# Pairwise products computed two samples per matmul, with new PSUM block layout, evacuation copies and pair extraction

A Trainium2 kernel in raw Bass, reviewed for correctness before it was run.

## The reference

~~~python
import numpy as np
import jax
import jax.numpy as jnp
def _softmax(x, axis=-1):
    return jax.nn.softmax(x, axis=axis)
def _gelu(x):
    return jax.nn.gelu(x, approximate=True)
def _silu(x):
    return jax.nn.silu(x)
def _sigmoid(x):
    return jax.nn.sigmoid(x)
def _layernorm(x, axis=-1, eps=1e-05):
    m = jnp.mean(x, axis=axis, keepdims=True)
    v = jnp.var(x, axis=axis, keepdims=True)
    return (x - m) / jnp.sqrt(v + eps)
def _scatter_add(tgt, idx, src, axis=0):
    return tgt.at[idx].add(src)
def _segment_sum(src, seg, n):
    return jax.ops.segment_sum(src, seg, n)
kernel_name = 'mk_dlrm_tower_d1_rec_r8_8e6c21'
def setup_inputs(seed: int=0):
    np.random.seed(seed)
    _w = jnp.asarray
    def _rec_inputs():
        import jax
        import jax.numpy as jnp
        _tk = jax.random.key(seed)
        ids = jnp.stack([jax.random.randint(jax.random.fold_in(_tk, 200 + f), (2048,), 0, v, jnp.int32) for f, v in enumerate([12500, 1250, 12500, 125000, 12500, 12500, 1000, 1250, 1250, 1000, 1250, 12500, 1250, 12500, 12500, 1000, 1000, 1000, 1000, 12500, 1000, 1250, 1000, 1250, 1250, 1000])], axis=1)
        tbl_0 = 0.05 * jax.random.normal(jax.random.fold_in(_tk, 500 + 0), (12500, 128), jnp.float32)
        tbl_1 = 0.05 * jax.random.normal(jax.random.fold_in(_tk, 500 + 1), (1250, 128), jnp.float32)
        tbl_2 = 0.05 * jax.random.normal(jax.random.fold_in(_tk, 500 + 2), (12500, 128), jnp.float32)
        tbl_3 = 0.05 * jax.random.normal(jax.random.fold_in(_tk, 500 + 3), (125000, 128), jnp.float32)
        tbl_4 = 0.05 * jax.random.normal(jax.random.fold_in(_tk, 500 + 4), (12500, 128), jnp.float32)
        tbl_5 = 0.05 * jax.random.normal(jax.random.fold_in(_tk, 500 + 5), (12500, 128), jnp.float32)
        tbl_6 = 0.05 * jax.random.normal(jax.random.fold_in(_tk, 500 + 6), (1000, 128), jnp.float32)
        tbl_7 = 0.05 * jax.random.normal(jax.random.fold_in(_tk, 500 + 7), (1250, 128), jnp.float32)
        tbl_8 = 0.05 * jax.random.normal(jax.random.fold_in(_tk, 500 + 8), (1250, 128), jnp.float32)
        tbl_9 = 0.05 * jax.random.normal(jax.random.fold_in(_tk, 500 + 9), (1000, 128), jnp.float32)
        tbl_10 = 0.05 * jax.random.normal(jax.random.fold_in(_tk, 500 + 10), (1250, 128), jnp.float32)
        tbl_11 = 0.05 * jax.random.normal(jax.random.fold_in(_tk, 500 + 11), (12500, 128), jnp.float32)
        tbl_12 = 0.05 * jax.random.normal(jax.random.fold_in(_tk, 500 + 12), (1250, 128), jnp.float32)
        tbl_13 = 0.05 * jax.random.normal(jax.random.fold_in(_tk, 500 + 13), (12500, 128), jnp.float32)
        tbl_14 = 0.05 * jax.random.normal(jax.random.fold_in(_tk, 500 + 14), (12500, 128), jnp.float32)
        tbl_15 = 0.05 * jax.random.normal(jax.random.fold_in(_tk, 500 + 15), (1000, 128), jnp.float32)
        tbl_16 = 0.05 * jax.random.normal(jax.random.fold_in(_tk, 500 + 16), (1000, 128), jnp.float32)
        tbl_17 = 0.05 * jax.random.normal(jax.random.fold_in(_tk, 500 + 17), (1000, 128), jnp.float32)
        tbl_18 = 0.05 * jax.random.normal(jax.random.fold_in(_tk, 500 + 18), (1000, 128), jnp.float32)
        tbl_19 = 0.05 * jax.random.normal(jax.random.fold_in(_tk, 500 + 19), (12500, 128), jnp.float32)
        tbl_20 = 0.05 * jax.random.normal(jax.random.fold_in(_tk, 500 + 20), (1000, 128), jnp.float32)
        tbl_21 = 0.05 * jax.random.normal(jax.random.fold_in(_tk, 500 + 21), (1250, 128), jnp.float32)
        tbl_22 = 0.05 * jax.random.normal(jax.random.fold_in(_tk, 500 + 22), (1000, 128), jnp.float32)
        tbl_23 = 0.05 * jax.random.normal(jax.random.fold_in(_tk, 500 + 23), (1250, 128), jnp.float32)
        tbl_24 = 0.05 * jax.random.normal(jax.random.fold_in(_tk, 500 + 24), (1250, 128), jnp.float32)
        tbl_25 = 0.05 * jax.random.normal(jax.random.fold_in(_tk, 500 + 25), (1000, 128), jnp.float32)
        _rk = jax.random.fold_in(_tk, 7)
        r_dense_features = -0.000520686 + 1.00062 * jax.random.normal(jax.random.fold_in(_rk, 101), (2048, 128), jnp.float32)
        W_top1 = 0.0405887 * jax.random.normal(jax.random.fold_in(_tk, 801), (607, 512), jnp.float32)
        W_top2 = 0.0441942 * jax.random.normal(jax.random.fold_in(_tk, 802), (512, 256), jnp.float32)
        W_top3 = 0.0625 * jax.random.normal(jax.random.fold_in(_tk, 803), (256, 1), jnp.float32)
        b_top1 = jnp.zeros((512,), jnp.float32)
        b_top2 = jnp.zeros((256,), jnp.float32)
        return (r_dense_features, ids, tbl_0, tbl_1, tbl_2, tbl_3, tbl_4, tbl_5, tbl_6, tbl_7, tbl_8, tbl_9, tbl_10, tbl_11, tbl_12, tbl_13, tbl_14, tbl_15, tbl_16, tbl_17, tbl_18, tbl_19, tbl_20, tbl_21, tbl_22, tbl_23, tbl_24, tbl_25, W_top1, b_top1, W_top2, b_top2, W_top3)
    r_dense_features, ids, tbl_0, tbl_1, tbl_2, tbl_3, tbl_4, tbl_5, tbl_6, tbl_7, tbl_8, tbl_9, tbl_10, tbl_11, tbl_12, tbl_13, tbl_14, tbl_15, tbl_16, tbl_17, tbl_18, tbl_19, tbl_20, tbl_21, tbl_22, tbl_23, tbl_24, tbl_25, W_top1, b_top1, W_top2, b_top2, W_top3 = _rec_inputs()
    def _L0_rec_setup():
        import jax, jax.numpy as jnp
        import numpy as np
        B, F, D = (2048, 26, 128)
        key = jax.random.key(seed)
        k1, k2 = jax.random.split(key)
        dense_features = jax.random.normal(k1, (B, D), dtype=jnp.float32)
        sparse_values = jax.random.normal(k2, (B, F, D), dtype=jnp.float32)
        return {'dense_features': dense_features, 'sparse_values': sparse_values}
    _L0_rec_all = _L0_rec_setup()
    _L0_rec_in = {k: v for k, v in _L0_rec_all.items() if k in ()}
    del _L0_rec_all
    return {'r_dense_features': r_dense_features, 'ids': ids, 'tbl_0': tbl_0, 'tbl_1': tbl_1, 'tbl_2': tbl_2, 'tbl_3': tbl_3, 'tbl_4': tbl_4, 'tbl_5': tbl_5, 'tbl_6': tbl_6, 'tbl_7': tbl_7, 'tbl_8': tbl_8, 'tbl_9': tbl_9, 'tbl_10': tbl_10, 'tbl_11': tbl_11, 'tbl_12': tbl_12, 'tbl_13': tbl_13, 'tbl_14': tbl_14, 'tbl_15': tbl_15, 'tbl_16': tbl_16, 'tbl_17': tbl_17, 'tbl_18': tbl_18, 'tbl_19': tbl_19, 'tbl_20': tbl_20, 'tbl_21': tbl_21, 'tbl_22': tbl_22, 'tbl_23': tbl_23, 'tbl_24': tbl_24, 'tbl_25': tbl_25, 'W_top1': W_top1, 'b_top1': b_top1, 'W_top2': W_top2, 'b_top2': b_top2, 'W_top3': W_top3}
def reference(r_dense_features, ids, tbl_0, tbl_1, tbl_2, tbl_3, tbl_4, tbl_5, tbl_6, tbl_7, tbl_8, tbl_9, tbl_10, tbl_11, tbl_12, tbl_13, tbl_14, tbl_15, tbl_16, tbl_17, tbl_18, tbl_19, tbl_20, tbl_21, tbl_22, tbl_23, tbl_24, tbl_25, W_top1, b_top1, W_top2, b_top2, W_top3):
    import jax
    import jax.numpy as jnp
    def _L0_rec_ref(dense_features, sparse_values):
        import jax, jax.numpy as jnp
        import numpy as np
        B, F, D = (2048, 26, 128)
        sd = jnp.einsum('bfd,bd->bf', sparse_values, dense_features)
        ss = jnp.einsum('bfd,bgd->bfg', sparse_values, sparse_values)
        iu, ju = jnp.triu_indices(F, k=1)
        pairs = ss[:, iu, ju]
        return jnp.concatenate([dense_features, sd, pairs], axis=1)
    e = jnp.stack([tbl_0[ids[:, 0]], tbl_1[ids[:, 1]], tbl_2[ids[:, 2]], tbl_3[ids[:, 3]], tbl_4[ids[:, 4]], tbl_5[ids[:, 5]], tbl_6[ids[:, 6]], tbl_7[ids[:, 7]], tbl_8[ids[:, 8]], tbl_9[ids[:, 9]], tbl_10[ids[:, 10]], tbl_11[ids[:, 11]], tbl_12[ids[:, 12]], tbl_13[ids[:, 13]], tbl_14[ids[:, 14]], tbl_15[ids[:, 15]], tbl_16[ids[:, 16]], tbl_17[ids[:, 17]], tbl_18[ids[:, 18]], tbl_19[ids[:, 19]], tbl_20[ids[:, 20]], tbl_21[ids[:, 21]], tbl_22[ids[:, 22]], tbl_23[ids[:, 23]], tbl_24[ids[:, 24]], tbl_25[ids[:, 25]]], axis=1)
    z = _L0_rec_ref(r_dense_features, e)
    z = z.reshape(z.shape[0], -1)
    h = jnp.concatenate([z, r_dense_features], axis=1)
    h = jnp.maximum(h @ W_top1 + b_top1, 0.0)
    h = jnp.maximum(h @ W_top2 + b_top2, 0.0)
    y = h @ W_top3
    return y
_drawn_inputs = setup_inputs
def setup_inputs(seed=0):
    import zlib
    import numpy as np
    out = dict(_drawn_inputs(seed))
    spreads = {'b_top1': (0.0, 0.1), 'b_top2': (0.0, 0.1)}
    factors = {}
    for name, (base, spread) in spreads.items():
        noise = np.random.default_rng([zlib.crc32(name.encode()), seed]).standard_normal(out[name].shape)
        drawn = base * np.exp(spread * noise) if base else spread * noise
        out[name] = jnp.asarray(drawn.astype(out[name].dtype))
    for name, factor in factors.items():
        out[name] = (out[name] * factor).astype(out[name].dtype)
    return out
~~~

## The kernel before

This version passed the check below.

~~~python
from contextlib import ExitStack
import concourse.bass as bass
from concourse import mybir
F32 = mybir.dt.float32
F32R = mybir.dt.float32r
I32 = mybir.dt.int32
ALU = mybir.AluOpType
ACT = mybir.ActivationFunctionType
P = 128
LOOKED_UP = (6, 9, 15, 16, 17, 18, 20)
GATHERED = tuple(f for f in range(26) if f not in LOOKED_UP)
FEATURES = 1 + len(GATHERED) + len(LOOKED_UP)
ROWS = 1 + len(GATHERED)
LOOKUPS = len(LOOKED_UP)
PAIRS = FEATURES * (FEATURES - 1) // 2
LATER = FEATURES - 1
BANK = 512
TILES = 4
CHUNK = TILES * P
GROUP = 4
GROUPS = P // GROUP
TALL = GROUP * FEATURES
WIDE = GROUP * LATER
QUAD = 32
ACROSS = (GROUP - 1) * QUAD + QUAD - 4
TURN = BANK // P
TURNS = -(-ROWS // TURN)
UNIT_BANKS = 2
PER_BANK = BANK // WIDE
UNIT = UNIT_BANKS * PER_BANK
UNITS = GROUPS // UNIT
COLS_TURNS = -(-LATER // TURN)
K_PAIRS = 3
PK = PAIRS // K_PAIRS
K1 = 1 + K_PAIRS
K_ROWS = 8
HOTS = LOOKUPS * K_ROWS
H1_SLOTS = 2
HOT_SLOTS = 4
ID_SLOTS = 2
BLOCKS = {
    ("unit", 2, 0): 4, ("unit", 2, 1): 4, ("unit", 2, 2): 4, ("unit", 2, 3): 4,
    ("unit", 3, 0): 4, ("unit", 3, 1): 4, ("unit", 3, 2): 4, ("unit", 3, 3): 4,
    ("columns", 6): 4, ("pairs", 2): 4,
    ("layer1", 0): 4, ("layer1", 1): 4, ("layer1", 2): 4, ("layer1", 3): 4,
}
FIRST_HOTS = ("unit", 1, 2)
LATE = 4
assert sum(BLOCKS.values()) == HOTS and sum(n for step, n in BLOCKS.items() if step[0] == "unit") == LATE * K_ROWS
STEPS = ([("unit", t, u) for t in range(TILES) for u in range(UNITS)] + [("columns", g) for g in range(COLS_TURNS)]
         + [("pairs", k) for k in range(K_PAIRS)] + [("layer1", n) for n in range(4)])
LAYER2_AFTER = ((), (0,), (), (1, 2))
DMA = 16
def offset(row):
    return row * FEATURES - row * (row + 1) // 2
def turn_range(g):
    return g * TURN, min((g + 1) * TURN, ROWS)
def turns_before(u, awaited):
    if awaited and u >= UNITS - 1:
        return range(TURNS - 1, TURNS - 1 + (u == UNITS))
    return range(-(-u * TURNS // UNITS), min(-(-(u + 1) * TURNS // UNITS), TURNS))
def blocks_before(step):
    return sum(BLOCKS.get(before, 0) for before in STEPS[:STEPS.index(step)])
def blocks_after(*step):
    return range(blocks_before(step), blocks_before(step) + BLOCKS.get(step, 0))
def hots_after(*step):
    ahead = [min(n + HOT_SLOTS, HOTS) for n in (blocks_before(step), blocks_before(step) + BLOCKS.get(step, 0))]
    if STEPS.index(step) <= STEPS.index(FIRST_HOTS):
        return range(ahead[1] if step == FIRST_HOTS else 0)
    return range(ahead[0], ahead[1])
def dlrm_tower(nc, dense, ids, ids_t, tables, w1, b1, w2, b2, w3, out):
    B, D = dense.shape
    H1, H2 = w1.shape[1], w2.shape[1]
    N1, N2 = H1 // P, H2 // P
    chunks = B // CHUNK
    RK = tables[LOOKED_UP[0]].shape[0] // K_ROWS
    assert D == P and PK * K_PAIRS == PAIRS and B % CHUNK == 0
    assert all(tables[f].shape[0] == RK * K_ROWS for f in LOOKED_UP) and K_ROWS % HOT_SLOTS == 0
    first_pair, dense_again = D, D + PAIRS
    ALL_TURNS, ALL_UNITS = TILES * TURNS, TILES * UNITS
    COLS_STEPS = (-(-COLS_TURNS // 2), COLS_TURNS // 2)
    with ExitStack() as ctx:
        def sb(name, shape, dt=F32):
            return ctx.enter_context(nc.sbuf_tensor(name, shape, dt))
        def sem(name):
            return ctx.enter_context(nc.semaphore(name))
        ident = sb("ident", [P, P])
        w1_hi = sb("w1_hi", [P, K1, H1], F32R)
        w1_lo = sb("w1_lo", [P, K1, H1], F32R)
        w2_hi = sb("w2_hi", [P, N1, H2], F32R)
        w2_lo = sb("w2_lo", [P, N1, H2], F32R)
        w3_sb = sb("w3_sb", [P, N2])
        b1_sb = sb("b1_sb", [P, N1])
        b2_sb = sb("b2_sb", [P, N2])
        table_hi = sb("table_hi", [RK, LOOKUPS, K_ROWS, D], F32R)
        table_lo = sb("table_lo", [RK, LOOKUPS, K_ROWS, D], F32R)
        row_number = sb("row_number", [RK, K_ROWS])
        row_number_int = sb("row_number_int", [RK, K_ROWS], I32)
        index = sb("index", [P, TILES, 26], I32)
        rows = sb("rows", [P, TILES, ROWS, D])
        turned = sb("turned", [P, 2, GROUPS, TALL])
        table_ids = sb("table_ids", [RK, ID_SLOTS, CHUNK], I32)
        one_hot = sb("one_hot", [RK, HOT_SLOTS, CHUNK], F32R)
        looked_up = sb("looked_up", [P, LOOKUPS, CHUNK])
        input_hi = sb("input_hi", [P, K1, CHUNK], F32R)
        input_lo = sb("input_lo", [P, K1, CHUNK], F32R)
        gram = sb("gram", [P, TILES * GROUPS, LATER])
        h1_hi = sb("h1_hi", [P, H1_SLOTS, CHUNK], F32R)
        h1_lo = sb("h1_lo", [P, H1_SLOTS, CHUNK], F32R)
        h2 = sb("h2", [P, N2, CHUNK])
        pairs = turned[:, (TILES - 1) % 2].rearrange("p i f -> p (i f)")[:, 0:GROUP * PAIRS].rearrange("p (q f) -> p q f", q=GROUP)
        h1_whole = gram[:].rearrange("p a f -> p (a f)")[:, 0:N1 * CHUNK].rearrange("p (n b) -> p n b", n=N1)
        y = h2[0:1, 0, :]
        raw = [room[0:RK, n * K_ROWS * D:(n + 1) * K_ROWS * D]
               for room in (turned[:].rearrange("p a i f -> p (a i f)"), h2[:].rearrange("p n b -> p (n b)"))
               for n in range(room.shape[1] // (K_ROWS * D))][0:LOOKUPS]
        w1_raw = gram[:].rearrange("p a f -> p (a f)")[:, 0:(K1 + 1) * H1].rearrange("p (k n) -> p k n", k=K1 + 1)
        w2_raw = looked_up[:, LOOKUPS - 2:LOOKUPS].rearrange("p s b -> p (s b)")
        assert N1 * H2 == 2 * CHUNK
        turn_bank = [ctx.enter_context(nc.psum_tensor(f"turn_bank{i}", [P, TURN, P], F32)) for i in range(2)]
        gram_bank = [ctx.enter_context(nc.psum_tensor(f"gram_bank{i}", [P, UNIT_BANKS, BANK], F32)) for i in range(2)]
        late_bank = [ctx.enter_context(nc.psum_tensor(f"late_bank{i}", [P, BANK], F32)) for i in range(2)]
        ident_made = sem("ident_made")
        numbers_made = sem("numbers_made")
        numbers_ready = sem("numbers_ready")
        weights_loaded = sem("weights_loaded")
        table_loaded = [sem(f"table_loaded{s}") for s in range(LOOKUPS)]
        hi_made = sem("hi_made")
        lo_made = sem("lo_made")
        w1_merged = sem("w1_merged")
        w1_hi_made = sem("w1_hi_made")
        w1_lo_made = sem("w1_lo_made")
        w2_hi_made = sem("w2_hi_made")
        w2_lo_made = sem("w2_lo_made")
        index_loaded = [sem(f"index_loaded{t}") for t in range(TILES)]
        dense_loaded = [sem(f"dense_loaded{t}") for t in range(TILES)]
        ids_loaded = [sem(f"ids_loaded{s}") for s in range(LOOKUPS)]
        gathers_begun = sem("gathers_begun")
        gathered = [[sem(f"gathered{t}_{g}") for g in range(TURNS)] for t in range(TILES)]
        one_hot_made = sem("one_hot_made")
        one_hot_used = sem("one_hot_used")
        found_copied = sem("found_copied")
        found_placed = sem("found_placed")
        rows_turned = sem("rows_turned")
        rows_copied = sem("rows_copied")
        gram_done = sem("gram_done")
        gaps_cleared = sem("gaps_cleared")
        gram_copied = [sem(f"gram_copied{i}") for i in range(2)]
        cols_turned = sem("cols_turned")
        cols_copied = [sem(f"cols_copied{i}") for i in range(2)]
        pairs_turned = sem("pairs_turned")
        pairs_hi_made = sem("pairs_hi_made")
        pairs_split = sem("pairs_split")
        dense_hi_made = sem("dense_hi_made")
        dense_split = sem("dense_split")
        h1_summed = sem("h1_summed")
        h1_made = sem("h1_made")
        h1_hi_made = sem("h1_hi_made")
        h1_split = sem("h1_split")
        h1_used = sem("h1_used")
        h2_summed = sem("h2_summed")
        h2_made = sem("h2_made")
        y_summed = sem("y_summed")
        y_copied = sem("y_copied")
        stored = sem("stored")
        w1_rows = w1[first_pair:first_pair + PAIRS, :].rearrange("(k p) n -> p k n", p=PK)
        weight_loads = [
            (w1_raw[:, 0, :], w1[0:D, :]),
            (w1_raw[0:PK, 1:K1, :], w1_rows),
            (w1_raw[:, K1, :], w1[dense_again:dense_again + D, :]),
            (w2_raw.rearrange("p (k n) -> p k n", k=N1), w2.rearrange("(k p) n -> p k n", p=P)),
            (w3_sb[:], w3),
            (b1_sb[:], b1),
            (b2_sb[:], b2),
        ]
        index_tiles = ids.rearrange("(n p) f -> n p f", p=P)
        dense_tiles = dense.rearrange("(n p) d -> n p d", p=P)
        free_bank = [gram_bank[i][:, b, :] for b in range(UNIT_BANKS) for i in range(2)]
        whole_turn_bank = [turn_bank[i][:].rearrange("p f b -> p (f b)") for i in range(2)]
        cols_bank = [*whole_turn_bank, *free_bank, whole_turn_bank[0]]
        pairs_bank = free_bank[0:K_PAIRS]
        h1_bank = [late_bank[n % 2][:] for n in range(N1)]
        h2_bank = [free_bank[K_PAIRS], free_bank[0]]
        y_bank = late_bank[0][0:1, :]
        assert len(cols_bank) == COLS_TURNS and len(h2_bank) == N2 and len(LAYER2_AFTER) == N1
        def copy_products(engine, c, n):
            mine = int(engine is nc.scalar)
            copy = nc.scalar.copy if mine else nc.vector.tensor_copy
            engine.wait_ge(gram_done, c * ALL_UNITS + n + 1)
            of = gram_bank[mine][0:ACROSS, 0, 0:UNIT * LATER].rearrange("p (k f) -> p k f", k=UNIT)
            copy(gram[0:ACROSS, n * UNIT:(n + 1) * UNIT, :], of).then_inc(gram_copied[mine], 1)
        def copy_cols(engine, c, g):
            copy = nc.scalar.copy if g % 2 else nc.vector.tensor_copy
            if g < 2:
                engine.wait_ge(dense_split, (c + 2) * TILES)
            engine.wait_ge(cols_turned, c * COLS_TURNS + g + 1)
            for i in range(g * TURN, min((g + 1) * TURN, LATER)):
                of = cols_bank[g][:, i % TURN * P:(i % TURN + 1) * P].rearrange("p (q f) -> p q f", q=GROUP)
                last = copy(pairs[:, :, offset(i):offset(i + 1)], of[:, :, i + 1:FEATURES])
            last.then_inc(cols_copied[g % 2], 1)
        def found_bank(s):
            return late_bank[s % 2][:] if s < LATE else whole_turn_bank[(s + 1) % 2]
        def height(k):
            return P if k == 0 else PK
        block = ctx.enter_context(nc.Block())
        @block.sync
        def _(sp):
            def load_tile(c, t):
                sp.wait_ge(rows_copied, c * ALL_TURNS + (t + 1) * TURNS)
                of = bass.ds(c * TILES + t, 1)
                sp.dma_start(index[:, t, :], index_tiles[of].rearrange("n p f -> p (n f)")).then_inc(index_loaded[t], DMA)
                sp.dma_start(rows[:, t, 0, :], dense_tiles[of].rearrange("n p d -> p (n d)")).then_inc(dense_loaded[t], DMA)
            def load_ids(c, s):
                if s >= ID_SLOTS:
                    sp.wait_ge(one_hot_made, c * HOTS + (s - ID_SLOTS + 1) * K_ROWS)
                sp.dma_start(table_ids[:, s % ID_SLOTS, :],
                             ids_t[LOOKED_UP[s], bass.ds(c * CHUNK, CHUNK)].partition_broadcast(RK)).then_inc(ids_loaded[s], DMA)
            def store(c):
                sp.wait_ge(y_copied, c + 2)
                sp.dma_start(out[bass.ds(c * CHUNK, CHUNK), :].rearrange("b n -> n b"), y).then_inc(stored, DMA)
            load_tile(0, 0)
            for s in range(LOOKUPS):
                sp.dma_start(raw[s], tables[LOOKED_UP[s]].rearrange("(p k) d -> p (k d)", k=K_ROWS)).then_inc(table_loaded[s], DMA)
                if s < ID_SLOTS:
                    load_ids(0, s)
                if s == 2:
                    load_tile(0, 1)
            load_ids(0, ID_SLOTS)
            for to, of in weight_loads:
                sp.dma_start(to, of).then_inc(weights_loaded, DMA)
            for s in range(ID_SLOTS + 1, LOOKUPS):
                load_ids(0, s)
            for t in range(2, TILES):
                load_tile(0, t)
            with sp.Fori(1, chunks) as c:
                load_tile(c, 0)
                sp.wait_ge(one_hot_made, c * HOTS)
                for s in range(ID_SLOTS):
                    load_ids(c, s)
                load_tile(c, 1)
                load_tile(c, 2)
                load_ids(c, ID_SLOTS)
                load_tile(c, 3)
                for s in range(ID_SLOTS + 1, LOOKUPS):
                    load_ids(c, s)
                store(c - 1)
            store(chunks - 1)
            sp.wait_ge(stored, (chunks + 1) * DMA)
        @block.gpsimd
        def _(pool):
            pool.memset(ident[:], 0.0).then_inc(ident_made, 1)
            pool.iota(row_number_int[:], pattern=[[1, K_ROWS]], base=0, channel_multiplier=K_ROWS).then_inc(numbers_made, 1)
            pool.wait_ge(ident_made, 1)
            pool.affine_select(out=ident[:], in_=ident[:], compare_op=ALU.not_equal, fill=1.0, base=0,
                               pattern=[[-1, P]], channel_multiplier=1).then_inc(ident_made, 1)
            with pool.Fori(0, chunks) as c:
                for t in range(TILES):
                    pool.wait_ge(index_loaded[t], (c + 1) * DMA)
                    pool.sem_inc(gathers_begun, 1)
                    for n, f in enumerate(GATHERED):
                        pool.indirect_dma_start(
                            out=rows[:, t, n + 1, :], out_offset=None, in_=tables[f],
                            in_offset=bass.IndirectOffsetOnAxis(ap=index[:, t, f:f + 1], axis=0),
                        ).then_inc(gathered[t][(n + 1) // TURN], DMA)
        @block.tensor
        def _(pe):
            def look_up(c, blocks):
                for n in blocks:
                    s, k = divmod(n, K_ROWS)
                    if k == 0 and s >= LATE:
                        pe.wait_ge(rows_copied, (c + 1) * ALL_TURNS)
                    if k == 0 and s >= 2:
                        pe.wait_ge(found_copied, (c + 1) * LOOKUPS + s - 1)
                    pe.wait_ge(one_hot_made, c * HOTS + n + 1)
                    hot = one_hot[:, n % HOT_SLOTS, :]
                    bank = found_bank(s)
                    pe.matmul(bank, table_hi[:, s, k, :], hot, start=k == 0, stop=False)
                    pe.matmul(bank, table_lo[:, s, k, :], hot, start=False, stop=k == K_ROWS - 1).then_inc(one_hot_used, 1)
            def turn_rows(c, t, turns):
                for g in turns:
                    n = t * TURNS + g
                    f0, f1 = turn_range(g)
                    if g == 0:
                        pe.wait_ge(dense_loaded[t], (c + 1) * DMA)
                        pe.wait_ge(found_copied, (c + 2) * LOOKUPS)
                    pe.wait_ge(gathered[t][g], (c + 1) * DMA * (f1 - f0 - (g == 0)))
                    pe.wait_ge(rows_copied, (c + 1) * ALL_TURNS + n - 1)
                    for f in range(f0, f1):
                        last = pe.transpose(turn_bank[n % 2][:, f - f0, :], rows[:, t, f, :], ident[:])
                    last.then_inc(rows_turned, 1)
            def products(c, t, u):
                if u == 0:
                    pe.wait_ge(rows_copied, (c + 1) * ALL_TURNS + (t + 1) * TURNS)
                    pe.wait_ge(found_placed, (c + 1) * TILES + t + 1)
                n = t * UNITS + u
                pe.wait_ge(gram_copied[n % 2], (c + 1) * (ALL_UNITS // 2) + n // 2)
                for k in range(UNIT):
                    for q in range(GROUP):
                        sample = turned[:, t % 2, u * UNIT + k, q * FEATURES:(q + 1) * FEATURES]
                        last = pe.matmul(gram_bank[n % 2][q * QUAD:q * QUAD + FEATURES, 0, k * LATER:(k + 1) * LATER],
                                         sample, sample[:, 0:LATER], start=True, stop=True)
                last.then_inc(gram_done, 1)
            def turn_products(c, g):
                if g == 0:
                    for i in range(2):
                        pe.wait_ge(gram_copied[i], (c + 2) * (ALL_UNITS // 2))
                if g == COLS_TURNS - 1:
                    pe.wait_ge(cols_copied[0], c * COLS_STEPS[0] + 1)
                for i in range(g * TURN, min((g + 1) * TURN, LATER)):
                    last = pe.transpose(cols_bank[g][:, i % TURN * P:i % TURN * P + ACROSS], gram[0:ACROSS, :, i],
                                        ident[0:ACROSS, 0:ACROSS])
                last.then_inc(cols_turned, 1)
            def turn_pairs(c, k):
                if k == 0:
                    for i in range(2):
                        pe.wait_ge(cols_copied[i], (c + 1) * COLS_STEPS[i])
                to = pairs_bank[k][0:PK, :].rearrange("p (t q i) -> p q t i", q=GROUP, i=GROUPS)
                for q in range(GROUP):
                    last = pe.transpose(to[:, q], pairs[:, q, k * PK:(k + 1) * PK], ident[:])
                last.then_inc(pairs_turned, 1)
            def add_layer1(c, n, k):
                p, cols = height(k), slice(n * P, (n + 1) * P)
                for w, x in ((w1_hi, input_hi), (w1_hi, input_lo), (w1_lo, input_hi)):
                    last = pe.matmul(h1_bank[n], w[0:p, k, cols], x[0:p, k, :],
                                     start=k == 0 and x is input_hi and w is w1_hi, stop=k == K1 - 1 and w is w1_lo)
                return last
            def dense_ahead(c, n, more):
                if n == 0:
                    pe.wait_ge(dense_split, (c + 2) * TILES)
                    pe.wait_ge(y_copied, c + 1)
                if more:
                    pe.wait_ge(found_copied, (c + 2) * LOOKUPS + LATE - 1 + n)
                add_layer1(c, n, 0)
            def layer1(c, n):
                if n >= 2:
                    pe.wait_ge(h1_made, (c + 1) * N1 + n - 1)
                for k in range(int(n < 2), K1):
                    if n == 0:
                        pe.wait_ge(pairs_split, c * K_PAIRS + k)
                    last = add_layer1(c, n, k)
                last.then_inc(h1_summed, 1)
            def layer2(c, k):
                pe.wait_ge(h1_split, c * N1 + k + 1)
                for n in range(N2):
                    for w, x in ((w2_hi, h1_hi), (w2_hi, h1_lo), (w2_lo, h1_hi)):
                        last = pe.matmul(h2_bank[n], w[:, k, n * P:(n + 1) * P], x[:, k % H1_SLOTS, :],
                                         start=k == 0 and x is h1_hi and w is w2_hi, stop=k == N1 - 1 and w is w2_lo)
                    if k == N1 - 1:
                        last.then_inc(h2_summed, 1)
                    elif n == N2 - 1:
                        last.then_inc(h1_used, 1)
            def layer3(c):
                for k in range(N2):
                    pe.wait_ge(h2_made, (c + 1) * N2 + k + 1)
                    last = pe.matmul(y_bank, w3_sb[:, k:k + 1], h2[:, k, :], start=k == 0, stop=k == N2 - 1)
                last.then_inc(y_summed, 1)
            def work_off(c, more):
                for t in range(TILES):
                    awaited = not more and t == TILES - 2
                    for u in range(UNITS):
                        if t + 1 < TILES:
                            turn_rows(c, t + 1, turns_before(u, awaited))
                        products(c, t, u)
                        if more:
                            if blocks_before(("unit", t, u)) == 0:
                                pe.wait_ge(y_copied, c + 1)
                            look_up(c + 1, blocks_after("unit", t, u))
                    if awaited:
                        turn_rows(c, t + 1, turns_before(UNITS, awaited))
                dense_ahead(c, 0, more)
                for g in range(COLS_TURNS):
                    turn_products(c, g)
                    if more:
                        if g == COLS_TURNS - 1:
                            pe.wait_ge(cols_copied[1], c * COLS_STEPS[1] + 1)
                        look_up(c + 1, blocks_after("columns", g))
                for k in range(K_PAIRS):
                    turn_pairs(c, k)
                    if more:
                        look_up(c + 1, blocks_after("pairs", k))
                dense_ahead(c, 1, more)
                for n in range(N1):
                    layer1(c, n)
                    if more:
                        look_up(c + 1, blocks_after("layer1", n))
                    for k in LAYER2_AFTER[n]:
                        layer2(c, k)
                if more:
                    turn_rows(c + 1, 0, range(0, 2))
                layer2(c, N1 - 1)
                if more:
                    turn_rows(c + 1, 0, range(2, TURNS))
                layer3(c)
            for s in range(LOOKUPS):
                pe.wait_ge(lo_made, s + 1)
                look_up(0, range(s * K_ROWS, (s + 1) * K_ROWS))
            pe.wait_ge(ident_made, 2)
            pe.wait_ge(gaps_cleared, 2)
            turn_rows(0, 0, range(TURNS))
            pe.wait_ge(weights_loaded, len(weight_loads) * DMA)
            pe.wait_ge(w1_lo_made, K1)
            pe.wait_ge(w2_lo_made, 1)
            with pe.Fori(0, chunks - 1) as c:
                work_off(c, True)
            work_off(chunks - 1, False)
        @block.scalar
        def _(act):
            def copy_found(c, blocks):
                for n in blocks:
                    s = n // K_ROWS
                    if n == 0:
                        act.wait_ge(found_placed, (c + 1) * TILES)
                    if n % K_ROWS == K_ROWS - 1:
                        act.wait_ge(one_hot_used, (c + 1) * HOTS + n + 1)
                        bank = found_bank(s)
                        nc.scalar.copy(looked_up[:, s, :], bank).then_inc(found_copied, 1)
            def copy_rows(c, t, turns):
                for g in turns:
                    n = t * TURNS + g
                    if g == 0:
                        act.wait_ge(dense_split, (c + 1) * TILES + t - 1)
                    act.wait_ge(rows_turned, c * ALL_TURNS + n + 1)
                    f0, f1 = turn_range(g)
                    to = turned[:, t % 2].rearrange("p i (q f) -> p f q i", q=GROUP)
                    of = turn_bank[n % 2][:, 0:f1 - f0, :].rearrange("p f (q i) -> p f q i", q=GROUP)
                    nc.scalar.copy(to[:, f0:f1], of).then_inc(rows_copied, 1)
            def copy_pairs(c, k):
                act.wait_ge(pairs_turned, c * K_PAIRS + k + 1)
                nc.scalar.copy(input_hi[0:PK, 1 + k, :], pairs_bank[k][0:PK, :]).then_inc(pairs_hi_made, 1)
            def relu1(c, n):
                act.wait_ge(h1_summed, c * N1 + n + 1)
                nc.scalar.activation(h1_whole[:, n, :], h1_bank[n], ACT.Relu,
                                     bias=b1_sb[:, n:n + 1]).then_inc(h1_made, 1)
            def relu2(c, n):
                if n == 0:
                    act.wait_ge(stored, (c + 1) * DMA)
                act.wait_ge(h2_summed, c * N2 + n + 1)
                nc.scalar.activation(h2[:, n, :], h2_bank[n], ACT.Relu,
                                     bias=b2_sb[:, n:n + 1]).then_inc(h2_made, 1)
            def copy_output(c):
                act.wait_ge(y_summed, c + 1)
                nc.scalar.copy(y, y_bank).then_inc(y_copied, 1)
            def work_off(c, more):
                for t in range(TILES):
                    awaited = not more and t == TILES - 2
                    for u in range(UNITS):
                        if t + 1 < TILES:
                            copy_rows(c, t + 1, turns_before(u, awaited))
                        if u % 2:
                            copy_products(act, c, t * UNITS + u)
                        if more:
                            copy_found(c + 1, blocks_after("unit", t, u))
                    if awaited:
                        copy_rows(c, t + 1, turns_before(UNITS, awaited))
                for g in range(COLS_TURNS):
                    if g % 2:
                        copy_cols(act, c, g)
                    if more:
                        copy_found(c + 1, blocks_after("columns", g))
                for k in range(K_PAIRS):
                    copy_pairs(c, k)
                    if more:
                        copy_found(c + 1, blocks_after("pairs", k))
                for n in range(N1):
                    relu1(c, n)
                    if more:
                        copy_found(c + 1, blocks_after("layer1", n))
                if more:
                    copy_rows(c + 1, 0, range(0, 2))
                for n in range(N2):
                    relu2(c, n)
                if more:
                    copy_rows(c + 1, 0, range(2, TURNS))
                copy_output(c)
            act.sem_inc(rows_copied, ALL_TURNS)
            act.sem_inc(found_copied, LOOKUPS)
            act.sem_inc(found_placed, TILES)
            act.sem_inc(gram_copied[1], ALL_UNITS // 2)
            act.sem_inc(h1_made, N1)
            act.sem_inc(h2_made, N2)
            act.sem_inc(y_copied, 1)
            act.sem_inc(stored, DMA)
            for s in range(LOOKUPS):
                act.wait_ge(table_loaded[s], DMA)
                nc.scalar.copy(table_hi[:, s].rearrange("p k d -> p (k d)"), raw[s]).then_inc(hi_made, 1)
            for s in range(LOOKUPS):
                if s == LOOKUPS - 2:
                    act.wait_ge(w2_lo_made, 1)
                copy_found(0, range(s * K_ROWS, (s + 1) * K_ROWS))
                if s == LOOKUPS - 3:
                    act.wait_ge(w1_merged, 1)
                    nc.scalar.copy(w2_hi[:].rearrange("p k n -> p (k n)"), w2_raw).then_inc(w2_hi_made, 1)
                    for k in range(K1):
                        nc.scalar.copy(w1_hi[0:height(k), k], w1_raw[0:height(k), k]).then_inc(w1_hi_made, 1)
            act.wait_ge(lo_made, LOOKUPS)
            act.wait_ge(w1_lo_made, K1)
            copy_rows(0, 0, range(TURNS))
            with act.Fori(0, chunks - 1) as c:
                work_off(c, True)
            work_off(chunks - 1, False)
        @block.vector
        def _(dve):
            def one_hots(c, blocks):
                for n in blocks:
                    s, k = divmod(n, K_ROWS)
                    if k == 0:
                        dve.wait_ge(ids_loaded[s], (c + 1) * DMA)
                    dve.wait_ge(one_hot_used, (c + 1) * HOTS + n - HOT_SLOTS + 1)
                    nc.vector.tensor_tensor(one_hot[:, n % HOT_SLOTS, :], table_ids[:, s % ID_SLOTS, :],
                                            row_number[:, k:k + 1].broadcast_to([RK, CHUNK]), ALU.is_equal).then_inc(one_hot_made, 1)
            def copy(to, of):
                return nc.vector.tensor_tensor(to, of, of, ALU.max)
            def place_found(c, t):
                dve.wait_ge(found_copied, (c + 2) * LOOKUPS)
                if t >= 2:
                    dve.wait_ge(gram_done, c * ALL_UNITS + (t - 1) * UNITS)
                to = turned[:, t % 2].rearrange("p i (q f) -> p f q i", q=GROUP)[:, ROWS:FEATURES]
                of = looked_up[:, :, t * P:(t + 1) * P].rearrange("p s (q i) -> p s q i", q=GROUP)
                copy(to, of).then_inc(found_placed, 1)
            def split_dense(c, t):
                samples = slice(t * P, (t + 1) * P)
                dense_t = turned[:, t % 2].rearrange("p i (q f) -> p f q i", q=GROUP)[:, 0]
                hi, lo = (part[:, 0, samples].rearrange("p (q i) -> p q i", q=GROUP) for part in (input_hi, input_lo))
                copy(hi, dense_t).then_inc(dense_hi_made, 1)
                dve.wait_ge(dense_hi_made, c * TILES + t + 1)
                nc.vector.tensor_tensor(lo, dense_t, hi.bitcast(F32), ALU.subtract).then_inc(dense_split, 1)
            def split_pairs(c, k):
                dve.wait_ge(pairs_hi_made, c * K_PAIRS + k + 1)
                nc.vector.tensor_tensor(input_lo[0:PK, 1 + k, :], pairs_bank[k][0:PK, :],
                                        input_hi[0:PK, 1 + k, :].bitcast(F32), ALU.subtract).then_inc(pairs_split, 1)
            def split_h1(c, n, more):
                if n >= H1_SLOTS:
                    dve.wait_ge(h1_used, c * (N1 - 1) + n - H1_SLOTS + 1)
                dve.wait_ge(h1_made, (c + 1) * N1 + n + 1)
                of_whole = copy if more else nc.vector.tensor_copy
                of_whole(h1_hi[:, n % H1_SLOTS, :], h1_whole[:, n, :]).then_inc(h1_hi_made, 1)
                dve.wait_ge(h1_hi_made, c * N1 + n + 1)
                nc.vector.tensor_tensor(h1_lo[:, n % H1_SLOTS, :], h1_whole[:, n, :],
                                        h1_hi[:, n % H1_SLOTS, :].bitcast(F32), ALU.subtract).then_inc(h1_split, 1)
            def work_off(c, more):
                place_found(c, 0)
                place_found(c, 1)
                for t in range(TILES):
                    for u in range(UNITS):
                        if u % 2 == 0:
                            copy_products(dve, c, t * UNITS + u)
                        if u == 0 and 0 < t < TILES - 1:
                            place_found(c, t + 1)
                        if u + 1 == UNITS:
                            split_dense(c, t)
                        if more:
                            one_hots(c + 1, hots_after("unit", t, u))
                for g in range(COLS_TURNS):
                    if g % 2 == 0:
                        copy_cols(dve, c, g)
                    if more:
                        one_hots(c + 1, hots_after("columns", g))
                for k in range(K_PAIRS):
                    split_pairs(c, k)
                    if more:
                        one_hots(c + 1, hots_after("pairs", k))
                for n in range(N1):
                    if more:
                        one_hots(c + 1, hots_after("layer1", n))
                    split_h1(c, n, more)
            dve.sem_inc(gram_copied[0], ALL_UNITS // 2)
            dve.sem_inc(one_hot_used, HOTS)
            dve.sem_inc(dense_split, TILES)
            for i in range(2):
                nc.vector.memset(gram_bank[i][:, 0, 0:UNIT * WIDE // GROUP], 0.0).then_inc(gaps_cleared, 1)
            dve.wait_ge(numbers_made, 1)
            nc.vector.tensor_copy(row_number[:], row_number_int[:]).then_inc(numbers_ready, 1)
            dve.wait_ge(numbers_ready, 1)
            one_hots(0, range(HOT_SLOTS))
            for s in range(LOOKUPS):
                dve.wait_ge(hi_made, s + 1)
                nc.vector.tensor_tensor(table_lo[:, s].rearrange("p k d -> p (k d)"), raw[s],
                                        table_hi[:, s].rearrange("p k d -> p (k d)").bitcast(F32), ALU.subtract).then_inc(lo_made, 1)
                one_hots(0, range(max(HOT_SLOTS, s * K_ROWS), (s + 1) * K_ROWS))
                if s == LOOKUPS - 3:
                    dve.wait_ge(weights_loaded, len(weight_loads) * DMA)
                    nc.vector.tensor_tensor(w1_raw[:, 0], w1_raw[:, 0], w1_raw[:, K1], ALU.add).then_inc(w1_merged, 1)
                if s == LOOKUPS - 1:
                    dve.wait_ge(w2_hi_made, 1)
                    nc.vector.tensor_tensor(w2_lo[:].rearrange("p k n -> p (k n)"), w2_raw,
                                            w2_hi[:].rearrange("p k n -> p (k n)").bitcast(F32), ALU.subtract).then_inc(w2_lo_made, 1)
                    for k in range(K1):
                        dve.wait_ge(w1_hi_made, k + 1)
                        nc.vector.tensor_tensor(w1_lo[0:height(k), k], w1_raw[0:height(k), k],
                                                w1_hi[0:height(k), k].bitcast(F32), ALU.subtract).then_inc(w1_lo_made, 1)
            dve.wait_ge(w1_lo_made, K1)
            dve.wait_ge(lo_made, LOOKUPS)
            with dve.Fori(0, chunks - 1) as c:
                work_off(c, True)
            work_off(chunks - 1, False)
_TABLES = [f"tbl_{i}" for i in range(26)]
_INS = ["r_dense_features", "ids", *_TABLES, "W_top1", "b_top1", "W_top2", "b_top2", "W_top3"]
_BY_PARTITION = ("b_top1", "b_top2", "W_top3")
def _rows_by_slot(d):
    at = {}
    for a in range(FEATURES):
        for b in range(a + 1, FEATURES):
            at[a, b] = d + len(at)
    table = [0] + [1 + f for f in GATHERED + LOOKED_UP]
    order = [at[tuple(sorted((table[a], table[b])))] for a in range(FEATURES) for b in range(a + 1, FEATURES)]
    return list(range(d)) + order + list(range(d + PAIRS, d + PAIRS + d))
def kernel(**inputs):
    import numpy as _np
    import concourse.bacc as _bacc
    from concourse import mybir as _mybir
    from concourse.bass_utils import run_bass_kernel_spmd as _run
    nc = _bacc.Bacc("TRN2", target_bir_lowering=False, num_devices=1, dynamic_dma_scratch_size=8192)
    given = {name: _np.asarray(inputs[name]) for name in _INS}
    for name in _BY_PARTITION:
        given[name] = given[name].reshape(-1, P).T
    given["W_top1"] = given["W_top1"][_rows_by_slot(given["r_dense_features"].shape[1])]
    given["ids_by_table"] = given["ids"].T
    arrays, args = {}, {}
    for name, a in given.items():
        a = _np.ascontiguousarray(a)
        arrays[f"in_{name}_dram"] = a
        args[name] = nc.dram_tensor(f"in_{name}_dram", a.shape, _mybir.dt.from_np(a.dtype), kind="ExternalInput").ap()
    shape = (given["r_dense_features"].shape[0], 1)
    out = nc.dram_tensor("out_0_dram", shape, F32, kind="ExternalOutput").ap()
    dlrm_tower(nc, args["r_dense_features"], args["ids"], args["ids_by_table"], [args[n] for n in _TABLES],
               args["W_top1"], args["b_top1"], args["W_top2"], args["b_top2"], args["W_top3"], out)
    r = _run(nc, [arrays], core_ids=[0])
    return r.results[0]["out_0_dram"]
~~~

## The change

The change halves the number of product matmuls. One matmul now takes two samples of 27 features as the stationary operand and the same two samples as the moving operand, which gives a 54 by 52 output whose diagonal blocks are the wanted products. The evacuation copies the second sample's column block over all partitions, then overwrites the first sample's rows with their own block, so every copy starts at partition 0 or 64. The later transposes and pair copies read the new layout of two halves of 54 rows at partitions 0 and 64.

~~~diff
--- before.py
+++ after.py
@@ -20,10 +20,12 @@
 GROUP = 4
 GROUPS = P // GROUP
 TALL = GROUP * FEATURES
 WIDE = GROUP * LATER
-QUAD = 32
-ACROSS = (GROUP - 1) * QUAD + QUAD - 4
+HALF = 64
+HALF_TALL, HALF_WIDE = GROUP // 2 * FEATURES, GROUP // 2 * LATER
+ACROSS = HALF + HALF_TALL
+SECOND, FIRST = [slice(0, ACROSS)], [slice(h * HALF, h * HALF + FEATURES) for h in range(2)]
 TURN = BANK // P
 TURNS = -(-ROWS // TURN)
 UNIT_BANKS = 2
 PER_BANK = BANK // WIDE
@@ -144,8 +146,9 @@
         rows_turned = sem("rows_turned")
         rows_copied = sem("rows_copied")
         gram_done = sem("gram_done")
         gaps_cleared = sem("gaps_cleared")
+        second_copied = [sem(f"second_copied{i}") for i in range(2)]
         gram_copied = [sem(f"gram_copied{i}") for i in range(2)]
         cols_turned = sem("cols_turned")
         cols_copied = [sem(f"cols_copied{i}") for i in range(2)]
         pairs_turned = sem("pairs_turned")
@@ -186,18 +189,25 @@
         def copy_products(engine, c, n):
             mine = int(engine is nc.scalar)
             copy = nc.scalar.copy if mine else nc.vector.tensor_copy
             engine.wait_ge(gram_done, c * ALL_UNITS + n + 1)
-            of = gram_bank[mine][0:ACROSS, 0, 0:UNIT * LATER].rearrange("p (k f) -> p k f", k=UNIT)
-            copy(gram[0:ACROSS, n * UNIT:(n + 1) * UNIT, :], of).then_inc(gram_copied[mine], 1)
+            of = gram_bank[mine][:, 0, 0:UNIT * HALF_WIDE].rearrange("p (k r f) -> p r k f", k=UNIT, r=GROUP // 2)
+            to = gram[:, n * UNIT:(n + 1) * UNIT, :]
+            for rows_of in SECOND:
+                copy(to[rows_of], of[rows_of, 1]).then_inc(second_copied[mine], 1)
+            engine.wait_ge(second_copied[mine], c * ALL_UNITS // 2 + n // 2 + 1)
+            for rows_of in FIRST:
+                last = copy(to[rows_of], of[rows_of, 0])
+            last.then_inc(gram_copied[mine], 1)
         def copy_cols(engine, c, g):
             copy = nc.scalar.copy if g % 2 else nc.vector.tensor_copy
             if g < 2:
                 engine.wait_ge(dense_split, (c + 2) * TILES)
             engine.wait_ge(cols_turned, c * COLS_TURNS + g + 1)
             for i in range(g * TURN, min((g + 1) * TURN, LATER)):
-                of = cols_bank[g][:, i % TURN * P:(i % TURN + 1) * P].rearrange("p (q f) -> p q f", q=GROUP)
-                last = copy(pairs[:, :, offset(i):offset(i + 1)], of[:, :, i + 1:FEATURES])
+                of = cols_bank[g][:, i % TURN * P:(i % TURN + 1) * P].rearrange("p (h f) -> p h f", h=2)[:, :, 0:HALF_TALL]
+                of = of.rearrange("p h (r f) -> p h r f", f=FEATURES)[:, :, :, i + 1:FEATURES]
+                last = copy(pairs[:, :, offset(i):offset(i + 1)].rearrange("p (h r) f -> p h r f", h=2), of)
             last.then_inc(cols_copied[g % 2], 1)
         def found_bank(s):
             return late_bank[s % 2][:] if s < LATE else whole_turn_bank[(s + 1) % 2]
         def height(k):
@@ -294,12 +304,13 @@
                     pe.wait_ge(found_placed, (c + 1) * TILES + t + 1)
                 n = t * UNITS + u
                 pe.wait_ge(gram_copied[n % 2], (c + 1) * (ALL_UNITS // 2) + n // 2)
                 for k in range(UNIT):
-                    for q in range(GROUP):
-                        sample = turned[:, t % 2, u * UNIT + k, q * FEATURES:(q + 1) * FEATURES]
-                        last = pe.matmul(gram_bank[n % 2][q * QUAD:q * QUAD + FEATURES, 0, k * LATER:(k + 1) * LATER],
-                                         sample, sample[:, 0:LATER], start=True, stop=True)
+                    for h in range(2):
+                        two = turned[:, t % 2, u * UNIT + k, h * HALF_TALL:(h + 1) * HALF_TALL]
+                        last = pe.matmul(gram_bank[n % 2][h * HALF:h * HALF + HALF_TALL, 0, k * HALF_WIDE:(k + 1) * HALF_WIDE],
+                                         two, two.rearrange("p (r f) -> p r f", f=FEATURES)[:, :, 0:LATER],
+                                         start=True, stop=True)
                 last.then_inc(gram_done, 1)
             def turn_products(c, g):
                 if g == 0:
                     for i in range(2):
@@ -566,9 +577,9 @@
             dve.sem_inc(gram_copied[0], ALL_UNITS // 2)
             dve.sem_inc(one_hot_used, HOTS)
             dve.sem_inc(dense_split, TILES)
             for i in range(2):
-                nc.vector.memset(gram_bank[i][:, 0, 0:UNIT * WIDE // GROUP], 0.0).then_inc(gaps_cleared, 1)
+                nc.vector.memset(gram_bank[i][:, 0, 0:UNIT * HALF_WIDE], 0.0).then_inc(gaps_cleared, 1)
             dve.wait_ge(numbers_made, 1)
             nc.vector.tensor_copy(row_number[:], row_number_int[:]).then_inc(numbers_ready, 1)
             dve.wait_ge(numbers_ready, 1)
             one_hots(0, range(HOT_SLOTS))
~~~

## The check

The check is the build for the chip, then a run in the instruction-level simulator with its race detector on. The run must end, and the outputs must be finite and agree with the reference within bounds. The ways it can end:

A. it passes
B. a data race: two accesses to the same memory (SBUF, PSUM or DRAM) that nothing orders, a PSUM bank conflict among them
C. a semaphore race: a wait that different increments can meet, or an increment or clear that is not ordered with a wait and can change what the wait sees
D. deadlock or hang: instructions wait on each other for ever, whether the build finds the cycle, the simulator stops, or the run times out
E. NaN or inf turns up in an output or on the way
F. wrong values: finite, but they differ from the reference by more than the check allows
G. a read of memory that was never written or still holds another tile's data, or an access out of bounds
H. the build refuses the kernel: no space, an operand or instruction that the hardware rules do not allow, or a check of the builder such as low-precision accumulation
I. the chip stops the program with an error

## The review, before the run

The constants are FEATURES 27, LATER 26, UNIT 8, UNITS 4, ALL_UNITS 16, HALF_TALL 54, HALF_WIDE 52 and ACROSS 118. `QUAD` has no remaining user.

**Matmul shape and bank.** The output is `h * HALF:h * HALF + HALF_TALL`, partitions 0..53 or 64..117. M=54 starting at 0 or 64 is a legal column tile position. Columns reach 8*52 = 416, inside one 512-column bank. The moving operand is [128, 2, 26] with step 27 and the output is [54, 52], so the free sizes agree and only the shapes differ. `turn_pairs` already writes a [117, 4, 32] output from a 128-wide operand, so unequal shapes have passed.

**Which values are kept.** Row r*27+j against column r*26+i is the product of features j and i of sample q = 2h+r. SECOND copies block r=1 to rows 0..117, so rows 27..53 and 91..117 are right and rows 0..26 and 64..90 hold cross-sample values. FIRST then writes block r=0 over 0..26 and 64..90, which are exactly the wrong rows.

**Write after write on `gram`.** SECOND and FIRST overlap on one engine. `engine.wait_ge(second_copied[mine], c * ALL_UNITS // 2 + n // 2 + 1)` orders them. Each engine calls this 8 times per chunk and increments once per call. Call j of chunk c waits for 8c+j+1, with n//2 running 0..7 for even and for odd n. Only one engine increments each semaphore.

**Reuse of the PSUM bank.** PE waits on `gram_copied`, which still rises once per call, on the second FIRST copy. SECOND has been waited for by then. The other FIRST copy precedes it in the same in-order queue, a pattern `copy_cols` already relies on. DVE and ACT use different banks.

**Uninitialised reads.** SECOND reads gap rows 54..63 in columns up to 415. The memset now covers `0:UNIT * HALF_WIDE` = 416 columns on all partitions, and PE waits for `gaps_cleared`. In later chunks those rows hold finite transposed or layer-2 values, written earlier in PE order. They reach transposed columns 54..63, which nothing reads. All of `gram[0:118]` is written before `turn_products` reads it.

**Written bits.** Every product is its own group with `start=True, stop=True`. Clearing bits in the two quadrants leaves earlier columns' data intact, and nothing accumulates there. The older layout already packed several such groups in one bank and quadrant. Later groups in these banks start afresh.

**Pair extraction.** `copy_cols` splits 128 columns into two halves of 64, keeps 54, then splits those into 2 by 27. It reads columns 0..53 and 64..117, all inside the 118 that the transpose writes. Source and destination are both [128, 2, 2, 26-i], since `offset(i+1)-offset(i)` is 26-i. Viewing q as (h r) keeps the old sample order. Three free dimensions already occur in `copy_rows` and `place_found`.

**Aliases of `gram`.** `w1_raw` is finished before either engine enters its loop, through `w1_lo_made`. `h1_whole` is split before the next chunk's products, because PE's last `layer2` waits for `h1_split`. Earlier transposes of `gram` precede the next `gram_done` in PE order. The extra copies follow the same `gram_done` wait.

**Numerics.** The wanted dot products keep their fp32 operands and their K=128 contraction. The discarded blocks cannot enter a sum.

**Least trust.** `c * ALL_UNITS // 2` parses as (c*16)//2, a floor division of a loop register expression. The other waits that halve `ALL_UNITS` write `(ALL_UNITS // 2)` in parentheses. The value is right for every c, so the only exposure is whether the builder lowers that operator. The unequal shapes of the matmul's output and moving operand are a smaller build risk.

Chances: A 0.87, B 0.03, C 0.01, D 0.01, E 0.01, F 0.02, G 0.01, H 0.04, I 0.00.

Forecast: A.

## The result

The version passed the check. It also gave the right result on a Trainium2 chip.

## An earlier try

An earlier version of this change read memory that it had not written, or went out of bounds:

~~~text
RuntimeError: Attempt to read data for psum tensor gram_bank0 (id: 3) accessed memory that's partially uninitialized
~~~

From that version to this one:

~~~diff
--- before.py
+++ after.py
@@ -578,7 +578,7 @@
             dve.sem_inc(one_hot_used, HOTS)
             dve.sem_inc(dense_split, TILES)
             for i in range(2):
-                nc.vector.memset(gram_bank[i][:, 0, 0:UNIT * WIDE // GROUP], 0.0).then_inc(gaps_cleared, 1)
+                nc.vector.memset(gram_bank[i][:, 0, 0:UNIT * HALF_WIDE], 0.0).then_inc(gaps_cleared, 1)
             dve.wait_ge(numbers_made, 1)
             nc.vector.tensor_copy(row_number[:], row_number_int[:]).then_inc(numbers_ready, 1)
             dve.wait_ge(numbers_ready, 1)
~~~

## Which parts matter

Each of these was run through the same check:

- the change without its part at lines 190 to 191 (from `of = gram_bank[mine][0:ACROSS, 0, 0:UNIT * LATER].rearrange("p (k f) -`) of the kernel before: gave wrong values ("output 0 (2048, 1): relative error 3.464e-01 (under 2e-2 is asked for); farthest at (1340, 0): -0.2764972746372223 for 0.02956615388393402")
- the change without its part at lines 570 to 570 (from `nc.vector.memset(gram_bank[i][:, 0, 0:UNIT * WIDE // GROUP], 0.0).then`) of the kernel before: read memory that it had not written, or went out of bounds ("RuntimeError: Attempt to read data for psum tensor gram_bank0 (id: 3) accessed memory that's partially uninitialized")

## Why

The change rests on two new facts about `gram_bank`: where each sample's block lies, and which bytes the wider evacuation reads.

**Layout.** One matmul writes 54 rows by 52 columns. Row r\*27+j and column r'\*26+i hold feature j of sample r times feature i of sample r'. Only r = r' is wanted.

The evacuation separates the two with `rearrange("p (k r f) -> p r k f", k=UNIT, r=GROUP // 2)`. `copy(to[rows_of], of[rows_of, 1])` fills rows 0..117 from block 1. That is right for rows 27..53 and 91..117, and holds cross-sample values in rows 0..26 and 64..90. `copy(to[rows_of], of[rows_of, 0])` then replaces exactly those rows, since `FIRST` is 0..26 and 64..90.

The run without this part decides its weight. The old copy reads columns 0..207 as eight blocks of 26. It therefore takes both column blocks of the first four pairs in each half and none of the last four. The output was wrong, with relative error 3.464e-01.

**The memset.** SECOND also covers gap rows 54..63, which no product matmul writes. Its columns are k\*52+26 to k\*52+51, up to 415. The old width, `UNIT * WIDE // GROUP`, is 8\*104//4 = 208, so blocks k = 4..7 of the gap rows had no writer before the first evacuation. `UNIT * HALF_WIDE` is 416 and covers them.

`pe.wait_ge(gaps_cleared, 2)` holds the products behind both memsets. The copies follow the products through `gram_done`. The earlier try and the run without this part both stopped on `gram_bank0` as partially uninitialized. The FIRST copies touch no gap row, so SECOND is the reader that explains the error.

In later chunks the gap rows hold finite values from the transposes and layer 2 that share the banks. They land in columns 54..63, in the first half, after the transpose, and `[:, :, 0:HALF_TALL]` drops those.

**Overlapping writes.** SECOND and FIRST write the same rows of `gram` on one engine. The order is explicit: `engine.wait_ge(second_copied[mine], c * ALL_UNITS // 2 + n // 2 + 1)`. Each engine makes 8 calls per chunk and one increment per call, so call j of chunk c waits for 8c+j+1. `second_copied` gets no starting increment, so the wait has no extra 8. An offset of `(c+1)` as in the `gram_copied` wait would leave the engine waiting for increments that only its own later calls make (not run). Whether the check needs this wait at all is also not run.

**Bank reuse.** PE still waits for `gram_copied`, raised once per call by the last FIRST copy. SECOND has been waited for by then. The other FIRST copy has only its place ahead on the same engine, the pattern that `copy_cols` already used in the version that passed. The race detector accepted it.

**Accumulation.** Each product is a complete group with `start=True, stop=True`. The Trainium skill's PSUM page says that such a start clears written bits, not data, over the bank and the quadrants written. Earlier blocks in the bank therefore survive.

**Pair reading.** The old `q` view would have taken 32-column strips. The new code takes halves of 64, keeps 54, and splits them into two of 27. The change without this part was not run, nor was the new matmul loop alone taken out.

## On a chip

The simulator refuses the read of never-written gap rows, while the skill's PSUM page says that nothing resets PSUM data within a process and that a kernel starts with what the previous one left. That page names no error for such a read, so a chip may well not report the narrower memset; that version on a chip is not run. The final version did give the right result on a Trainium2 chip.

## The review in hindsight

The forecast was right. The step that decided it is under uninitialised reads: "SECOND reads gap rows 54..63 in columns up to 415. The memset now covers `0:UNIT * HALF_WIDE` = 416 columns on all partitions". The earlier try and the left-out run, which are the same code, failed on exactly this quantity, with 208 columns in place of 416. The paragraph on which values are kept was also right, and the run with the old evacuation shows that the old way of reading the bank does not fit the new layout.

The review gave the least trust to `c * ALL_UNITS // 2`, whose value it had shown to be right; its doubt was whether the builder lowers that operator, and the builder did. The memset width, which the review had checked by count, was the line whose old form failed: a copy reads rows that no product matmul writes, and in the first chunk nothing but that line initialises them.

## What to carry to other kernels

When an evacuation copy is widened to take in rows or columns that the matmuls leave unwritten, compute the exact range it reads and compare it with every initialising write, including widths derived from old constants. When a matmul's output layout changes, follow it through the evacuation copies and write down which rows and columns hold wanted values. If a copy deliberately writes rows that a second copy then replaces, check that the second covers exactly the wrong rows and that a wait orders the two.
